# A change to a kernel

A Trainium2 kernel in raw Bass. Each change is traced through the code before it is run; then its result is given, and at the end why.

## The inputs

The reference program's inputs, by name, type and shape:

~~~text
x: float32 [2, 512, 128]
ctx_1024: float32 [2, 32, 128]
mask_BxS2_bk1: bool [2, 32]
mask_BxS2_bk0: bool [2, 32]
L0_xattn_Wq: float32 [128, 128]
L0_xattn_Wk: float32 [128, 128]
L0_xattn_Wv: float32 [128, 128]
L0_xattn_Wo: float32 [128, 128]
L0_ffn_gate_w: float32 [128, 8]
L0_ffn_sh_gate: float32 [128, 256]
L0_ffn_sh_up: float32 [128, 256]
L0_ffn_sh_down: float32 [256, 128]
L0_ffn_rt_gate: float32 [8, 128, 256]
L0_ffn_rt_up: float32 [8, 128, 256]
L0_ffn_rt_down: float32 [8, 256, 128]
L1_xattn_rms_scale: float32 [128]
L1_xattn_q_w: float32 [4, 128, 32]
L1_xattn_kv_w: float32 [2, 1, 128, 32]
L1_xattn_out_w: float32 [4, 32, 128]
L1_ffn_gate_w: float32 [128, 8]
L1_ffn_w1: float32 [8, 128, 512]
L1_ffn_b1: float32 [8, 512]
L1_ffn_w2: float32 [8, 512, 128]
L1_ffn_b2: float32 [8, 128]
~~~

## The kernel

This version passes the check below. Parts that the changes do not touch are left out, as marked.

~~~python
from contextlib import ExitStack
import numpy as np
import concourse.bass as bass
from concourse import mybir
ALU = mybir.AluOpType
ACT = mybir.ActivationFunctionType
F32 = mybir.dt.float32
F32R = mybir.dt.float32r
BF16 = mybir.dt.bfloat16
U8 = mybir.dt.uint8
U32 = mybir.dt.uint32
AX_X = mybir.AxisListType.X
P = 128
B, S, D = 2, 512, 128
T = S // P
SC = 32
H0, H1 = 16, 4
HD0, HD1 = D // H0, D // H1
E = 8
I0 = 256
C0 = I0 // P
F1 = 512
C1 = F1 // P
U0 = E + 1
W0C = 2 * I0 + C0 * D
W1C = F1 + C1 * D
RAW = 3
LAG0, LAG1 = 3, 3
EARLY = 5
HB, HR = 4, 4
N0, N1 = U0 * C0, E * C1
LN_EPS, RMS_EPS = 1e-5, 1e-6
MASKED0, MASKED1 = 3.0e38, 2.3819763e38
ATT0 = dict(stats=0, normed=1, turned=3, sub01=4, sub23=6, exp=7, sums=8, pt01=10, pt23=11, add=13, normed2=14,
            turned2=16, route=17)
ATT0_PE = dict(normed=2, scores01=3, scores23=5, probs01=9, probs23=10, out=12, normed2=15, logits=16)
ATT1 = [dict(y=2, add_y=4, normed=5, turned=7, rotate=8, softmax=10, exp=10, sums=11, pt=13, add=14, normed2=15,
             turned2=17, route=18, ct=21, b2c=22),
        dict(y=3, add_y=6, normed=8, turned=11, rotate=13, softmax=16, exp=17, sums=18, pt=21, add=24, normed2=26,
             turned2=29, route=32, ct=35, b2c=37)]
ATT1_PE = [dict(y=3, normed=6, queries=7, scores=9, probs=12, out=13, normed2=16, logits=17, weights=20, bias=21),
           dict(y=5, normed=10, queries=12, scores=15, probs=20, out=23, normed2=28, logits=30, weights=34, bias=36)]
PA_ = dict(ctxT=0, wkT=64, wvT=192, bm0s=320, bm0=336, wq=352, ident=480, woT=608, _end=736)
PA_KEYS = PA_["wq"]
PB_ = dict(qw=0, kw=128, vw=160, ow=192, rms=320, gate0=321, gate1=329, b1=337, bm1=369, bm1s=373,
           cosk=377, sink=409, iota=441, _end=449)
def two_moe_layers(nc, x, pack_a, pack_b, selectors, b2_rows, rope_q, ctx, masks, w0, w1, out):
    with ExitStack() as stack:
        def sb(name, shape, dt=F32):
            return stack.enter_context(nc.sbuf_tensor(name, shape, dt))
        def sem(name):
            return stack.enter_context(nc.semaphore(name))
        bank = [stack.enter_context(nc.psum_tensor(f"bank{i}", [P, 512], F32)) for i in range(8)]
        def tiles(ap):
            return ap.rearrange("p (t d) -> p t d", t=T)
        X = sb("X", [P, B, T, D])
        pa = sb("pa", [P, PA_["_end"]])
        pb = sb("pb", [P, PB_["_end"]])
        b2 = sb("b2", [2 * E, D])
        rope = sb("rope", [P, 2, S])
        ctx_sb = sb("ctx_sb", [B * SC, D])
        mask_u8 = sb("mask_u8", [1, 2, B * SC], U8)
        maskb = sb("maskb", [1, 2, B * SC], BF16)
        ones1 = sb("ones1", [1, P], BF16)
        neg_half = sb("neg_half", [P, T])
        KVbd = sb("KVbd", [P, 2, B, H0, SC])
        Kbd, Vbd = KVbd[:, 0], KVbd[:, 1]
        M0 = sb("M0", [P, B, 512])
        VW0 = sb("VW0", [P, B, 4, D])
        zT = sb("zT", [P, S])
        Sc = sb("Sc", [P, T, H0, SC])
        PT = KVbd[:].rearrange("p k b h s -> p (k b h s)").rearrange("p (t c q) -> p t c q", t=T, c=4)
        mx0 = sb("mx0", [P, T, H0])
        sm0 = sb("sm0", [P, T, H0])
        rs0 = sb("rs0", [P, T, H0])
        csq = sb("csq", [B * SC, D])
        cms = sb("cms", [B * SC, 1])
        cve = sb("cve", [B * SC, 1])
        crs = sb("crs", [B * SC, 1])
        mn = sb("mn", [B * SC, D])
        mnT = sb("mnT", [P, B * SC])
        rms1 = sb("rms1", [P, 1])
        wq1 = sb("wq1", [P, H1, HD1])
        wq1s = sb("wq1s", [P, H1, HD1])
        wk1 = sb("wk1", [P, H1, HD1])
        wk1s = sb("wk1s", [P, H1, HD1])
        wv1 = sb("wv1", [P, H1, HD1])
        kr = sb("kr", [P, 3, B, SC])
        Kbd1 = sb("Kbd1", [P, B, H1, SC])
        Vbd1 = sb("Vbd1", [P, B, H1, SC])
        VW1 = sb("VW1", [P, B, D])
        qr = sb("qr", [P, 2, S])
        S1 = sb("S1", [P, T * H1, SC])
        P1T = sb("P1T", [P, T, P])
        mx1 = sb("mx1", [P, T * H1])
        sm1 = sb("sm1", [P, T * H1])
        rs1 = sb("rs1", [P, T * H1])
        st = sb("st", [P, T, 6])
        mv = sb("mv", [P, T, 2])
        ve = sb("ve", [P, T])
        rstd = sb("rstd", [P, T])
        ZA = sb("ZA", [P, T, D])
        ZF = sb("ZF", [P, B, T, D])
        gates = sb("gates", [P, 2, 2, E], F32R)
        zhi = sb("zhi", [P, B, S], F32R)
        zlo = sb("zlo", [P, B, S], F32R)
        lg = sb("lg", [P, T, E])
        top = sb("top", [P, T, 8])
        ix = sb("ix", [P, T, 8], U32)
        ixf = sb("ixf", [P, T, 2])
        th = sb("th", [P, T])
        df = sb("df", [P, T])
        sc = sb("sc", [P, T, 2])
        oh = sb("oh", [P, T, E])
        oh2 = sb("oh2", [P, T, E])
        ohs = sb("ohs", [P, B, T, E])
        cmb = sb("cmb", [P, T, E])
        c16 = sb("c16", [P, T, 2 * E], F32R)
        cT16 = sb("cT16", [2 * E, B, S], F32R)
        selr = sb("selr", [2 * E, E, P], F32R)
        b2hi = sb("b2hi", [2 * E, D], F32R)
        b2lo = sb("b2lo", [2 * E, D], F32R)
        b2c = sb("b2c", [P, S])
        raw = sb("raw", [P, RAW, W1C])
        whi = sb("whi", [P, E * W1C], F32R)
        wlo = sb("wlo", [P, E * W1C], F32R)
        w0hi, w0lo = (w[:, 0:U0 * W0C].rearrange("p (u c) -> p u c", u=U0) for w in (whi, wlo))
        w1hi, w1lo = (w[:].rearrange("p (e c) -> p e c", e=E) for w in (whi, wlo))
        xm = sb("xm", [P, 2, T, D])
        xmhi = sb("xmhi", [P, 2, S], F32R)
        xmlo = sb("xmlo", [P, 2, S], F32R)
        sg = sb("sg", [P, 2, S])
        h = sb("h", [P, HB, S])
        hhi = sb("hhi", [P, HR, S], F32R)
        hlo = sb("hlo", [P, HR, S], F32R)
        yT = sb("yT", [P, S])
        cbs = sg
        ym = xm[:].rearrange("p k t d -> p k (t d)")
        sel = ym[0:2 * E].rearrange("p a b -> p (a b)")
        acc = sb("acc", [P, S])
        ident = pa[:, PA_["ident"]:PA_["ident"] + P]
        def a_(name, n):
            return pa[:, PA_[name]:PA_[name] + n]
        def b_(name, n):
            return pb[:, PB_[name]:PB_[name] + n]
        def over_rows(ap, n):
            return ap.unsqueeze(1).to_broadcast([ap.shape[0], n, ap.shape[1]])
        def over_cols(ap, n):
            return ap.unsqueeze(2).to_broadcast([ap.shape[0], ap.shape[1], n])
        names = """keys_in pa_in pb_in sel_in b2_in rope_in ctx_in mask_in out_stored
            const_set maskb_set kv0_psum kbd0_set m0_psum m0_set vbd0_set vw0_psum vw0_set
            csq_set cve_set crs_set mn_set mnT_psum mnT_set rms1_set wts1_set kv1_psum kr_parts kr_set kvbd1_set
            vw1_psum vw1_set sel_set b2hi_set b2lo_set
            stats_set aggr_set ve_set rstd_set za_set zf_set x_updated
            zaT_psum zaT_set s_psum mx0_set s_sub s_exp sm0_set rs0_set pT_psum pT_set o_psum
            zfT_psum zhi_set zlo_set gates_hi_set gates_set lg_psum lg_set top_set ix_set ixf_set oh_set th_set sc_set ohs_set
            yT_set yT_psum q_psum q_sin q_set l1_psum mx1_set s1_sub s1_exp sm1_set rs1_set p1_norm p1T_psum
            p1T_set o1_psum df_set sc1_set oh2_set ohw_set cmb_set c16hi_set c16_set cT_psum cT_set b2_psum b2c_set
            w0hi_set w1hi_set w_lo_set xm_set xmT_psum xmhi_set xmlo_set gu_psum silu_set h_set hhi_set hlo_set
            down0_done up_psum gelu_hi_set gelu_set hi1_set lo1_set down1_done cb_psum cbs_set ym_set acc_set
            accT_psum last_psum""".split()
        s = {n: sem(n) for n in names}
        x_in = [sem(f"x_in{g}") for g in range(B)]
        p_norm = [sem(f"p_norm{t}") for t in range(T)]
        w_in = [sem(f"w_in{i}") for i in range(RAW)]
        X_ORDER = [("a", 0), ("a", 1), ("f", 0), ("b", 0), ("f", 1), ("b", 1), ("o", 0), ("o", 1)]
        LN_ORDER = [("a", 0), ("A", 0), ("a", 1), ("A", 1), ("b", 0), ("B", 0), ("b", 1), ("B", 1)]
        def x_count(stage, g):
            return T * (X_ORDER.index((stage, g)) + 1)
        def ln_count(stage, g):
            return LN_ORDER.index((stage, g)) + 1
        def scores_bank(g, t):
            return bank[6 + t % 2 if g else 4 + t]
        def out_tile(g, t):
            return (bank[6] if g else bank[t])[:, t * D:(t + 1) * D]
        def last_bank(t):
            return bank[(6, 7, 5, 1)[t]]
        def r_count(layer, g):
            return layer * B + g + 1
        def gu_after(n):
            return 2 * C0 * ((n // E) * U0 + n % E + 2)
        def w1_free(e):
            units = min(U0, -(-(e + 1) * W1C // W0C))
            return N0 + units * C0
        W1_AT0 = {w1_free(e) - N0 + LAG0 + 1: e for e in range(E) if w1_free(e) - N0 + LAG0 + 1 < N0}
        W1_AT1 = {3 + 2 * k: e for k, e in enumerate(sorted(set(range(E)) - set(W1_AT0.values())))}
        def turns_masked(g, u, c):
            return u + 1 < U0 and c == 0
        def tick(*sides):
            for side in sides:
                next(side, None)
        x_d = x.rearrange("b (p t) d -> b p (t d)", t=T)
        out_d = out.rearrange("b (p t) d -> b p (t d)", t=T)
        block = stack.enter_context(nc.Block())
        @block.sync
        def _(sp):
            sp.dma_start(X[:, 0].rearrange("p t d -> p (t d)"), x_d[0]).then_inc(x_in[0], 16)
            sp.dma_start(pa[:, PA_KEYS:], pack_a[:, PA_KEYS:]).then_inc(s["pa_in"], 16)
            sp.wait_ge(s["pa_in"], 16)
            for w in range(U0 + E):
                if w == 2:
                    sp.dma_start(X[:, 1].rearrange("p t d -> p (t d)"), x_d[1]).then_inc(x_in[1], 16)
                if w >= RAW:
                    sp.wait_ge(s["w_lo_set"], w - RAW + 1)
                if w < U0:
                    sp.dma_start(raw[:, w % RAW, 0:W0C], w0[w]).then_inc(w_in[w % RAW], 16)
                else:
                    sp.dma_start(raw[:, w % RAW, :], w1[w - U0]).then_inc(w_in[w % RAW], 16)
            for g in range(B):
                parts = 1 if g == 0 else 2
                for k in range(parts):
                    n = T // parts
                    sp.wait_ge(s["x_updated"], x_count("o", g) - T + (k + 1) * n)
                    sp.dma_start(out_d[g][:, k * n * D:(k + 1) * n * D],
                                 X[:, g, k * n:(k + 1) * n].rearrange("p t d -> p (t d)")).then_inc(s["out_stored"], 16)
            sp.wait_ge(s["out_stored"], 16 * 3)
        @block.gpsimd
        def _(pool):
            nc.gpsimd.memset(neg_half[:], -0.5)
            nc.gpsimd.memset(ones1[:], 1.0).then_inc(s["const_set"], 1)
            pool.wait_ge(s["const_set"], 1)
            def power(stage, g):
                pool.wait_ge(s["ve_set"], ln_count(stage, g))
                nc.gpsimd.tensor_tensor(rstd[:], ve[:], neg_half[:], ALU.pow).then_inc(s["rstd_set"], 1)
            def context_power():
                pool.wait_ge(s["cve_set"], 1)
                nc.gpsimd.tensor_tensor(crs[:], cve[:], neg_half[0:B * SC, 0:1], ALU.pow).then_inc(s["crs_set"], 1)
            def weights_low(w):
                r = w % RAW
                if w < U0:
                    hi, lo, c = w0hi[:, w], w0lo[:, w], W0C
                    pool.wait_ge(s["w0hi_set"], w + 1)
                else:
                    hi, lo, c = w1hi[:, w - U0], w1lo[:, w - U0], W1C
                    pool.wait_ge(s["w1hi_set"], w - U0 + 1)
                pool.wait_ge(w_in[r], 16 * (w // RAW + 1))
                nc.gpsimd.tensor_tensor(lo, raw[:, r, 0:c], hi.bitcast(F32), ALU.subtract).then_inc(s["w_lo_set"], 1)
            def normalise0(g, t):
                pool.wait_ge(s["rs0_set"], g * T + t + 1)
                nc.gpsimd.tensor_tensor(Sc[:, t], Sc[:, t],
                                        over_cols(rs0[:, t], SC), ALU.mult).then_inc(p_norm[t], 1)
            def attention0(g):
                at = ATT0
                for k in range(max(at.values()) + 1):
                    if k == at["stats"]:
                        power("a", g)
                    if k == at["sums"]:
                        if g == 0:
                            weights_low(0)
                            weights_low(1)
                        for t in range(T if g else T - 1):
                            normalise0(g, t)
                        if g == 0:
                            context_power()
                            weights_low(2)
                    if k == at["add"]:
                        power("A", g)
                    yield
            def attention1(g):
                at = ATT1[g]
                for k in range(max(at.values()) + 1):
                    if k == at["add_y"]:
                        power("b", g)
                    if k == at["rotate"]:
                        pool.wait_ge(s["q_sin"], g + 1)
                        nc.gpsimd.tensor_tensor(qr[:, 0], qr[:, 0], qr[:, 1], ALU.add).then_inc(s["q_set"], 1)
                    if k == at["add"]:
                        power("B", g)
                    yield
            def mask_x(n):
                g, e = divmod(n, E)
                if n == 0:
                    pool.wait_ge(s["sel_set"], 1)
                pool.wait_ge(s["ohs_set"], g + 1)
                if n >= 2:
                    pool.wait_ge(s["xmT_psum"], n - 1)
                nc.gpsimd.tensor_tensor(xm[:, n % 2], ZF[:, g], over_cols(ohs[:, g, :, e], D),
                                        ALU.mult).then_inc(s["xm_set"], 1)
            def add_y(n):
                g, e = divmod(n, E)
                pool.wait_ge(s["ym_set"], n + 1)
                if e == 0:
                    pool.wait_ge(s["b2c_set"], g + 1)
                    if g:
                        pool.wait_ge(s["accT_psum"], g)
                else:
                    pool.wait_ge(s["acc_set"], n)
                nc.gpsimd.tensor_tensor(acc[:], ym[:, n % 2], b2c[:] if e == 0 else acc[:],
                                        ALU.add).then_inc(s["acc_set"], 1)
            for _ in attention0(0):
                pass
            for w in range(3, EARLY):
                weights_low(w)
            mask_x(0)
# ... lines 295 to 306 left out
            for g in range(B):
                for e in range(E):
                    for c in range(C1):
                        tick(*beside[1 + g:])
                        if c == C1 - 1 and g * E + e >= 1:
                            add_y(g * E + e - 1)
                        if g == 0 and e * C1 + c in W1_AT1:
                            weights_low(U0 + W1_AT1[e * C1 + c])
        @block.scalar
        def _(act):
# ... lines 317 to 323 left out
            def copy(out_, in_):
                return nc.scalar.activation(out_, in_, ACT.Copy)
            def attention0(g):
                at = ATT0
                for k in range(max(at.values()) + 1):
                    if k == at["turned"]:
                        act.wait_ge(s["zaT_psum"], g + 1)
                        if g:
                            act.wait_ge(s["s_psum"], T * g)
                        copy(zT[:], bank[6][:]).then_inc(s["zaT_set"], 1)
                        if g == 0:
                            weights0_high(0)
                            weights0_high(1)
                    if k == at["exp"]:
                        for t in range(T):
                            if g == 0 and t == T - 1:
                                setup_products()
                                weights0_high(2)
                            act.wait_ge(s["s_sub"], g * T + t + 1)
                            nc.scalar.activation(Sc[:, t], Sc[:, t], ACT.Exp).then_inc(s["s_exp"], 1)
                        if g:
                            nc.scalar.preload_act_table(ACT.Silu)
                    for kk, t0 in ((at["pt01"], 0), (at["pt23"], 2)):
                        if k == kk:
                            for t in (t0, t0 + 1):
# ... lines 349 to 351 left out
                                copy(PT[:, t], tiles(scores_bank(g, t)[:])).then_inc(s["pT_set"], 1)
                    if k == at["add"] and g == 0:
                        act.wait_ge(s["mnT_psum"], 1)
                        copy(mnT[:], bank[4][:, 0:B * SC]).then_inc(s["mnT_set"], 1)
# ... lines 356 to 369 left out
            def attention1(g):
                at = ATT1[g]
                for k in range(max(at.values()) + 1):
                    if k == at["y"]:
# ... lines 374 to 376 left out
                        copy(yT[:], bank[4][:]).then_inc(s["yT_set"], 1)
                    if k == at["turned"]:
                        act.wait_ge(s["zaT_psum"], B + g + 1)
                        if g:
# ... lines 381 to 383 left out
                        copy(zT[:], bank[7][:]).then_inc(s["zaT_set"], 1)
                    if k == at["exp"]:
                        act.wait_ge(s["s1_sub"], g + 1)
                        nc.scalar.activation(S1[:], S1[:], ACT.Exp).then_inc(s["s1_exp"], 1)
                        nc.scalar.preload_act_table(ACT.Gelu if g else ACT.Silu)
                    if k == at["pt"]:
                        act.wait_ge(s["p1T_psum"], g + 1)
                        if g:
                            act.wait_ge(s["o1_psum"], g)
                        copy(P1T[:], tiles(bank[7][:])).then_inc(s["p1T_set"], 1)
                    if k == at["turned2"]:
                        act.wait_ge(s["zfT_psum"], r_count(1, g))
# ... lines 396 to 409 left out
            def masked_high(n):
                act.wait_ge(s["xmT_psum"], n + 1)
                if n >= 2:
                    act.wait_ge(s["gu_psum"], gu_after(n - 2))
                copy(xmhi[:, n % 2], bank[5][:]).then_inc(s["xmhi_set"], 1)
            def hidden_high(i):
                act.wait_ge(s["h_set"], i + 1)
                if i >= HR:
                    act.wait_ge(s["down0_done"], i - HR + 1)
                copy(hhi[:, i % HR], h[:, i % HB]).then_inc(s["hhi_set"], 1)
            def weights1_high(e):
                w = U0 + e
                act.wait_ge(w_in[w % RAW], 16 * (w // RAW + 1))
                act.wait_ge(s["down0_done"], w1_free(e))
                copy(w1hi[:, e], raw[:, w % RAW, :]).then_inc(s["w1hi_set"], 1)
            def weights0_high(w):
                act.wait_ge(w_in[w % RAW], 16 * (w // RAW + 1))
                copy(w0hi[:, w], raw[:, w % RAW, 0:W0C]).then_inc(s["w0hi_set"], 1)
            def folded_keys(b):
                act.wait_ge(s["m0_psum"], b + 1)
                copy(M0[:, b], bank[b][:]).then_inc(s["m0_set"], 1)
            def copy_weights(n):
                act.wait_ge(s["cb_psum"], n + 1)
                if n >= 2:
                    act.wait_ge(s["ym_set"], n - 1)
                copy(cbs[:, n % 2], bank[5][:]).then_inc(s["cbs_set"], 1)
            def setup_products():
                folded_keys(1)
                for b in range(B):
                    act.wait_ge(s["vw0_psum"], b + 1)
                    copy(VW0[:, b], tiles(bank[2 + b][:])).then_inc(s["vw0_set"], 1)
            def setup_later():
                act.wait_ge(s["sel_in"], 16)
                copy(selr[:].rearrange("k e p -> k (e p)"), sel).then_inc(s["sel_set"], 1)
                act.wait_ge(s["b2_in"], 16)
                copy(b2hi[:], b2[:]).then_inc(s["b2hi_set"], 1)
# ... lines 446 to 468 left out
            for g in range(B):
                for e in range(E):
                    for c in range(C1):
                        j = g * N1 + e * C1 + c
                        tick(*beside[1 + g:])
                        act.wait_ge(s["up_psum"], j + 1)
                        if j >= HB:
                            act.wait_ge(s["lo1_set"], j - HB + 1)
                        else:
                            act.wait_ge(s["hlo_set"], B * N0 - HB + j + 1)
                        bias = pb[:, PB_["b1"] + e * C1 + c:PB_["b1"] + e * C1 + c + 1]
                        nc.scalar.activation(h[:, j % HB], bank[j % 3][:], ACT.Gelu, bias=bias).then_inc(s["gelu_set"], 1)
                        if j % 2:
                            if j >= HR:
                                act.wait_ge(s["down1_done"], j - HR + 1)
                            else:
                                act.wait_ge(s["down0_done"], B * N0 - HR + j + 1)
                            nc.scalar.activation(hhi[:, j % HR], bank[j % 3][:], ACT.Gelu,
                                                 bias=bias).then_inc(s["gelu_hi_set"], 1)
                        if c == 0 and g * E + e:
# ... lines 489 to 493 left out
        def _(dve):
            v = nc.vector
            def statistics(stage, g, added=False):
                n = ln_count(stage, g)
                for t in range(T + 1 if added else T):
                    if added and t < T:
                        dve.wait_ge(s["o_psum"], g * T + t + 1)
                        v.tensor_tensor(X[:, g, t], X[:, g, t], out_tile(g, t),
                                        ALU.add).then_inc(s["x_updated"], 1)
                    if added and t:
                        dve.wait_ge(s["x_updated"], x_count("a", g) - T + t)
# ... lines 505 to 511 left out
                if stage == "b":
                    v.tensor_scalar(ve[:], mv[:, :, 1], 1.0 + RMS_EPS, RMS_EPS * LN_EPS, ALU.mult,
                                    ALU.add).then_inc(s["ve_set"], 1)
                else:
                    v.tensor_scalar(ve[:], mv[:, :, 1], LN_EPS, None, ALU.add).then_inc(s["ve_set"], 1)
            def normalise(stage, g, out_):
                dve.wait_ge(s["rstd_set"], ln_count(stage, g))
                for t in range(T):
                    v.tensor_scalar(out_[:, t], X[:, g, t], mv[:, t, 0:1], rstd[:, t:t + 1], ALU.subtract,
                                    ALU.mult).then_inc(s["za_set" if stage in "ab" else "zf_set"], 1)
            def setup0():
                dve.wait_ge(s["mask_in"], 16)
                for k, fill in enumerate((MASKED0, MASKED1)):
                    last = v.tensor_scalar(maskb[:, k], mask_u8[:, k], -1.0, fill, ALU.add, ALU.mult)
                last.then_inc(s["maskb_set"], 1)
                dve.wait_ge(s["kv0_psum"], 1)
                blocks_of_keys(0)
            def blocks_of_keys(b):
                v.tensor_tensor(Kbd[:, b], over_rows(bank[7][:, b * SC:(b + 1) * SC], H0),
                                over_cols(a_("bm0s", H0), SC), ALU.mult).then_inc(s["kbd0_set"], 1)
            def setup0_rest():
                blocks_of_keys(1)
                for b in range(B):
                    last = v.tensor_tensor(Vbd[:, b], over_rows(bank[7][:, (B + b) * SC:(B + b + 1) * SC], H0),
                                           over_cols(a_("bm0", H0), SC), ALU.mult)
                last.then_inc(s["vbd0_set"], 1)
            def setup1_weights():
# ... lines 539 to 542 left out
                dve.wait_ge(s["csq_set"], 2)
                v.tensor_scalar(cve[:], cms[:], 1.0 / D, RMS_EPS, ALU.mult, ALU.add).then_inc(s["cve_set"], 1)
                dve.wait_ge(s["pb_in"], 16)
                both = b_("gate0", 2 * E).rearrange("p (l e) -> p l e", l=2)
                v.tensor_copy(gates[:, :, 0], both).then_inc(s["gates_hi_set"], 1)
                dve.wait_ge(s["gates_hi_set"], 1)
                v.tensor_tensor(gates[:, :, 1], both, gates[:, :, 0].bitcast(F32),
                                ALU.subtract).then_inc(s["gates_set"], 1)
                v.tensor_scalar(rms1[:], b_("rms", 1), 1.0, None, ALU.add).then_inc(s["rms1_set"], 1)
                dve.wait_ge(s["rms1_set"], 1)
                q4 = b_("qw", P).rearrange("p (h d) -> p h d", h=H1)
                half = HD1 // 2
                v.tensor_scalar(wq1[:], q4, rms1[:], None, ALU.mult)
                v.tensor_scalar(wq1s[:, :, 0:half], q4[:, :, half:HD1], rms1[:], None, ALU.mult)
                v.tensor_scalar(wq1s[:, :, half:HD1], q4[:, :, 0:half], rms1[:], None, ALU.mult)
                kw = b_("kw", HD1)
                v.tensor_scalar(wk1[:], over_rows(kw, H1), rms1[:], None, ALU.mult)
                v.tensor_scalar(wk1s[:, :, 0:half], over_rows(kw[:, half:HD1], H1), rms1[:], None, ALU.mult)
                v.tensor_scalar(wk1s[:, :, half:HD1], over_rows(kw[:, 0:half], H1), rms1[:], None, ALU.mult)
                v.tensor_scalar(wv1[:], over_rows(b_("vw", HD1), H1), rms1[:], None,
                                ALU.mult).then_inc(s["wts1_set"], 1)
            def setup1_keys():
# ... lines 565 to 568 left out
                dve.wait_ge(s["kr_parts"], 1)
                v.tensor_tensor(kr[:, 2], kr[:, 0], kr[:, 1], ALU.add).then_inc(s["kr_set"], 1)
                for b in range(B):
                    v.tensor_tensor(Vbd1[:, b], over_rows(kv[:, 2, b], H1), over_cols(b_("bm1", H1), SC), ALU.mult)
                dve.wait_ge(s["kr_set"], 1)
                for b in range(B):
                    last = v.tensor_tensor(Kbd1[:, b], over_rows(kr[:, 2, b], H1), over_cols(b_("bm1s", H1), SC),
                                           ALU.mult)
                last.then_inc(s["kvbd1_set"], 1)
            def add_x(g, src):
                v.tensor_tensor(X[:, g], X[:, g], tiles(src), ALU.add).then_inc(s["x_updated"], T)
            def split_rows(layer, g):
                n = r_count(layer, g)
                dve.wait_ge(s["zhi_set"], n)
                v.tensor_tensor(zlo[:, g], bank[7][:], zhi[:, g].bitcast(F32), ALU.subtract).then_inc(s["zlo_set"], 1)
# ... lines 584 to 602 left out
            def less_maximum0(g, t):
                n = g * T + t
                dve.wait_ge(s["s_psum"], n + 1)
                scores = scores_bank(g, t)[:].rearrange("p (h s) -> p h s", h=H0)
                v.reduce_max(mx0[:, t], scores, AX_X).then_inc(s["mx0_set"], 1)
                dve.wait_ge(s["mx0_set"], n + 1)
                if g:
                    dve.wait_ge(s["pT_psum"], (g - 1) * T + t + 1)
                v.tensor_tensor(Sc[:, t], scores, over_cols(mx0[:, t], SC), ALU.subtract).then_inc(s["s_sub"], 1)
            def sums0(g, t):
                n = g * T + t
                dve.wait_ge(s["s_exp"], n + 1)
                v.reduce_sum(sm0[:, t], Sc[:, t], AX_X).then_inc(s["sm0_set"], 1)
                dve.wait_ge(s["sm0_set"], n + 1)
                if g:
                    dve.wait_ge(p_norm[t], g)
                v.reciprocal(rs0[:, t], sm0[:, t]).then_inc(s["rs0_set"], 1)
            def attention0(g):
                at = ATT0
                for k in range(max(at.values()) + 1):
                    if k == at["stats"]:
                        dve.wait_ge(x_in[g], 16)
                        statistics("a", g)
                        if g == 0:
                            setup0()
                    if k == at["normed"]:
                        if g:
                            dve.wait_ge(s["zaT_psum"], g)
# ... lines 631 to 636 left out
                    if k == at["sub23"]:
# ... lines 638 to 641 left out
                        less_maximum0(g, 3)
                    if k == at["sums"]:
                        for t in range(0 if g else 2, T):
                            sums0(g, t)
                        if g == 0:
                            dve.wait_ge(s["rs0_set"], T)
                            v.tensor_tensor(Sc[:, T - 1], Sc[:, T - 1], over_cols(rs0[:, T - 1], SC),
                                            ALU.mult).then_inc(p_norm[T - 1], 1)
                            setup1_weights()
                    if k == at["add"]:
                        if g == 0:
                            dve.wait_ge(s["crs_set"], 1)
                            v.tensor_scalar(mn[:], ctx_sb[:], crs[:], None, ALU.mult).then_inc(s["mn_set"], 1)
                            statistics("A", g, added=True)
                        else:
# ... lines 657 to 659 left out
                            statistics("A", g)
                    if k == at["normed2"]:
                        normalise("A", g, ZF[:, g])
                        if g == 0:
# ... lines 664 to 666 left out
                    if k == at["route"]:
                        route(0, g)
                        dve.wait_ge(s["th_set"], r_count(0, g))
                        v.tensor_scalar(sc[:, :, 0], th[:], 0.5, 0.5, ALU.mult, ALU.add).then_inc(s["sc_set"], 1)
                        dve.wait_ge(s["sc_set"], g + 1)
                        dve.wait_ge(s["oh_set"], r_count(0, g))
                        v.tensor_tensor(ohs[:, g], oh[:], over_cols(sc[:, :, 0], E), ALU.mult).then_inc(s["ohs_set"], 1)
                    yield
            def attention1(g):
                at = ATT1[g]
                for k in range(max(at.values()) + 1):
                    if k == at["add_y"]:
                        dve.wait_ge(s["yT_psum"], g + 1)
                        add_x(g, bank[6][:])
                        dve.wait_ge(s["x_updated"], x_count("f", g))
                        statistics("b", g)
                    if k == at["normed"]:
                        dve.wait_ge(s["zaT_psum"], B + g)
                        normalise("b", g, ZA)
                    if k == at["rotate"]:
                        dve.wait_ge(s["q_psum"], 2 * g + 1)
                        dve.wait_ge(s["rope_in"], 16)
                        if g:
                            dve.wait_ge(s["l1_psum"], g)
                        v.tensor_tensor(qr[:, 0], bank[6][:], rope[:, 0], ALU.mult)
                        dve.wait_ge(s["q_psum"], 2 * g + 2)
                        v.tensor_tensor(qr[:, 1], bank[7][:], rope[:, 1], ALU.mult).then_inc(s["q_sin"], 1)
                    if k == at["softmax"]:
                        dve.wait_ge(s["l1_psum"], g + 1)
                        logits = bank[6][:].rearrange("p (n s) -> p n s", s=SC)
                        v.reduce_max(mx1[:], logits, AX_X).then_inc(s["mx1_set"], 1)
                        dve.wait_ge(s["mx1_set"], g + 1)
                        if g:
                            dve.wait_ge(s["p1T_psum"], g)
                        v.tensor_tensor(S1[:], logits, over_cols(mx1[:], SC), ALU.subtract).then_inc(s["s1_sub"], 1)
                    if k == at["sums"]:
                        dve.wait_ge(s["s1_exp"], g + 1)
                        v.reduce_sum(sm1[:], S1[:], AX_X).then_inc(s["sm1_set"], 1)
                        dve.wait_ge(s["sm1_set"], g + 1)
                        v.reciprocal(rs1[:], sm1[:]).then_inc(s["rs1_set"], 1)
                        dve.wait_ge(s["rs1_set"], g + 1)
                        v.tensor_tensor(S1[:], S1[:], over_cols(rs1[:], SC), ALU.mult).then_inc(s["p1_norm"], 1)
                    if k == at["add"]:
                        dve.wait_ge(s["o1_psum"], g + 1)
                        add_x(g, bank[6][:])
                        dve.wait_ge(s["x_updated"], x_count("b", g))
                        statistics("B", g)
                    if k == at["normed2"]:
                        dve.wait_ge(s["xm_set"], (g + 1) * E)
                        normalise("B", g, ZF[:, g])
# ... lines 717 to 719 left out
                    if k == at["route"]:
# ... lines 721 to 723 left out
                        dve.wait_ge(s["th_set"], r_count(1, g))
                        v.tensor_scalar(sc[:, :, 0], th[:], 0.5, 0.5, ALU.mult, ALU.add)
                        v.tensor_scalar(sc[:, :, 1], th[:], -0.5, 0.5, ALU.mult, ALU.add).then_inc(s["sc1_set"], 1)
                        dve.wait_ge(s["sc1_set"], g + 1)
                        dve.wait_ge(s["oh2_set"], g + 1)
                        v.tensor_tensor(oh[:], oh[:], over_cols(sc[:, :, 0], E), ALU.mult)
                        v.tensor_tensor(oh2[:], oh2[:], over_cols(sc[:, :, 1], E), ALU.mult).then_inc(s["ohw_set"], 1)
                        dve.wait_ge(s["ohw_set"], g + 1)
                        v.tensor_tensor(cmb[:], oh[:], oh2[:], ALU.add).then_inc(s["cmb_set"], 1)
                        dve.wait_ge(s["cmb_set"], g + 1)
                        if g:
# ... lines 735 to 740 left out
            def last_add():
                for t in range(T):
                    dve.wait_ge(s["last_psum"], t + 1)
                    v.tensor_tensor(X[:, 1, t], X[:, 1, t], last_bank(t)[:, 0:D],
                                    ALU.add).then_inc(s["x_updated"], 1)
            def masked_low(n):
                dve.wait_ge(s["xmhi_set"], n + 1)
                if n >= 2:
                    dve.wait_ge(s["gu_psum"], gu_after(n - 2))
                v.tensor_tensor(xmlo[:, n % 2], bank[5][:], xmhi[:, n % 2].bitcast(F32),
                                ALU.subtract).then_inc(s["xmlo_set"], 1)
            def hidden_low(i):
                dve.wait_ge(s["hhi_set"], i + 1)
                if i >= HR:
                    dve.wait_ge(s["down0_done"], i - HR + 1)
                v.tensor_tensor(hlo[:, i % HR], h[:, i % HB], hhi[:, i % HR].bitcast(F32),
                                ALU.subtract).then_inc(s["hlo_set"], 1)
            for _ in attention0(0):
# ... lines 759 to 763 left out
            for g in range(B):
                for u in range(U0):
                    for c in range(C0):
# ... lines 767 to 769 left out
                        dve.wait_ge(s["gu_psum"], 2 * i + 2)
                        if i >= HB:
                            dve.wait_ge(s["hhi_set"], i - HB + 1)
                            dve.wait_ge(s["hlo_set"], i - HB + 1)
                        v.tensor_tensor(h[:, i % HB], sg[:, i % 2], bank[2 * (i % 2) + 1][:],
                                        ALU.mult).then_inc(s["h_set"], 1)
                        if turns_masked(g, u, c):
# ... lines 777 to 780 left out
            def weigh_y(n):
                dve.wait_ge(s["down1_done"], C1 * (n + 1))
                dve.wait_ge(s["cbs_set"], n + 1)
                if n >= 2:
                    dve.wait_ge(s["acc_set"], n - 1)
                v.tensor_tensor(ym[:, n % 2], bank[3 + n % 2][:], cbs[:, n % 2], ALU.mult).then_inc(s["ym_set"], 1)
            for g in range(B):
                for e in range(E):
                    for c in range(C1):
                        j = g * N1 + e * C1 + c
                        tick(*beside[1 + g:])
                        dve.wait_ge(s["gelu_set"], j + 1)
                        if j >= HR:
                            dve.wait_ge(s["down1_done"], j - HR + 1)
                        else:
                            dve.wait_ge(s["down0_done"], B * N0 - HR + j + 1)
                        if j % 2:
                            dve.wait_ge(s["gelu_hi_set"], j // 2 + 1)
                        else:
                            v.tensor_copy(hhi[:, j % HR], h[:, j % HB]).then_inc(s["hi1_set"], 1)
                            dve.wait_ge(s["hi1_set"], j // 2 + 1)
                        v.tensor_tensor(hlo[:, j % HR], h[:, j % HB], hhi[:, j % HR].bitcast(F32),
                                        ALU.subtract).then_inc(s["lo1_set"], 1)
                        if c == LAG1 and g * E + e:
                            weigh_y(g * E + e - 1)
                        if g == 1 and e == 2 and c == 2:
# ... lines 807 to 811 left out
        def _(pe):
            mm, tr = nc.tensor.matmul, nc.tensor.transpose
            def product(out_, hi, lo, xhi, xlo, start, stop):
                mm(out_, hi, xhi, start=start, stop=False)
                mm(out_, hi, xlo, start=False, stop=False)
                return mm(out_, lo, xhi, start=False, stop=stop)
            def transpose_tiles(dst, src, rows_set=None, n=0):
                for t in range(T):
                    if rows_set:
                        pe.wait_ge(s[rows_set], (n - 1) * T + t + 1)
                    last = tr(dst[:, t * P:(t + 1) * P], src[:, t], ident)
                return last
            def scores0(g, t):
                if g and t >= 2:
                    pe.wait_ge(s["s_sub"], g * T + t - 1)
                elif g == 0 and t == 3:
                    pe.wait_ge(s["vbd0_set"], 1)
                elif g and t == 1:
                    pe.wait_ge(s["zlo_set"], g)
                o = scores_bank(g, t)[:]
                mm(o, zT[:, t * P:(t + 1) * P], M0[:, g], start=True, stop=False)
                mm(o, ones1[:], over_rows(maskb[:, 0, g * SC:(g + 1) * SC], H0), start=False,
                   stop=True).then_inc(s["s_psum"], 1)
            def transpose_probs0(g, t):
                pe.wait_ge(p_norm[t], g + 1)
                if t < 2 or g == 0:
                    pe.wait_ge(s["s_sub"], g * T + T)
                else:
                    pe.wait_ge(s["pT_set"], g * T + t - 1)
                for c in range(4):
                    last = tr(scores_bank(g, t)[:, c * P:(c + 1) * P], Sc[:, t, 4 * c:4 * c + 4].rearrange("p h s -> p (h s)"), ident)
                last.then_inc(s["pT_psum"], 1)
            def output0(g, t):
                pe.wait_ge(s["vw0_set"], B)
                pe.wait_ge(s["m0_set"], B)
                pe.wait_ge(s["pT_set"], g * T + t + 1)
                if g and t == 0:
                    pe.wait_ge(s["pT_set"], (g + 1) * T)
                for c in range(4):
                    last = mm(out_tile(g, t), PT[:, t, c], VW0[:, g, c], start=(c == 0),
                              stop=(c == 3))
                last.then_inc(s["o_psum"], 1)
            def logits(layer, g):
                n = r_count(layer, g)
                pe.wait_ge(s["zlo_set"], n)
                pe.wait_ge(s["gates_set"], 1)
                pe.wait_ge(s["x_updated"], x_count("b" if layer else "a", g))
                for t in range(T):
                    hi, lo = (z[:, g, t * P:(t + 1) * P] for z in (zhi, zlo))
                    o = bank[6][:, 2 * t * E:2 * (t + 1) * E]
                    mm(o, hi, gates[:, layer].rearrange("p k e -> p (k e)"), start=True, stop=False)
                    last = mm(o[:, 0:E], lo, gates[:, layer, 0], start=False, stop=True)
                last.then_inc(s["lg_psum"], 1)
            def attention0(g):
                at = ATT0_PE
                for k in range(max(at.values()) + 1):
                    if k == 0 and g == 1:
# ... lines 869 to 873 left out
                        last.then_inc(s["vw1_psum"], 1)
                    if k == at["normed"]:
                        if g:
                            pe.wait_ge(s["vw1_set"], 1)
# ... lines 878 to 902 left out
                    if k == at["out"]:
                        for t in range(0 if g else 2, T):
                            output0(g, t)
                        if g == 0:
                            context1()
                    if k == at["normed2"]:
                        transpose_tiles(bank[7], ZF[:, g], "zf_set", r_count(0, g)).then_inc(s["zfT_psum"], 1)
                    if k == at["logits"]:
                        logits(0, g)
                    yield
            def keep_busy(n, idle=bank[5]):
                for _ in range(n):
                    mm(idle[:], ones1[:], over_rows(ones1[:], T), start=True, stop=True)
            def setup0_keys():
                pe.wait_ge(s["keys_in"], 16)
                mm(bank[7][:, 0:B * SC], a_("wkT", D), a_("ctxT", B * SC), start=True, stop=True)
                mm(bank[7][:, B * SC:2 * B * SC], a_("wvT", D), a_("ctxT", B * SC), start=True,
                   stop=True).then_inc(s["kv0_psum"], 1)
                fold_keys(0)
            def fold_keys(b):
                pe.wait_ge(s["pa_in"], 16)
                pe.wait_ge(s["kbd0_set"], b + 1)
                mm(bank[b][:], a_("wq", D), Kbd[:, b].rearrange("p h s -> p (h s)"), start=True,
                   stop=True).then_inc(s["m0_psum"], 1)
            def fold_values():
                pe.wait_ge(s["vbd0_set"], 1)
                for b in range(B):
                    for c in range(4):
                        last = mm(bank[2 + b][:, c * D:(c + 1) * D],
                                  Vbd[:, b, 4 * c:4 * c + 4].rearrange("p h s -> p (h s)"), a_("woT", D),
                                  start=True, stop=True)
                    last.then_inc(s["vw0_psum"], 1)
            def context1():
                pe.wait_ge(s["mn_set"], 1)
                tr(bank[4][:, 0:B * SC], mn[:], ident[0:B * SC, 0:B * SC]).then_inc(s["mnT_psum"], 1)
                pe.wait_ge(s["mnT_set"], 1)
                pe.wait_ge(s["wts1_set"], 1)
                for k, w in enumerate((wk1, wk1s, wv1)):
                    last = mm(bank[5][:, k * B * SC:(k + 1) * B * SC], w[:].rearrange("p h d -> p (h d)"), mnT[:],
                              start=True, stop=True)
                last.then_inc(s["kv1_psum"], 1)
            def attention1(g):
                at = ATT1_PE[g]
                for k in range(max(at.values()) + 1):
                    if k == at["y"]:
# ... lines 948 to 954 left out
                        last.then_inc(s["yT_psum"], 1)
                    if k == at["normed"]:
                        transpose_tiles(bank[7], ZA, "za_set", B + g + 1).then_inc(s["zaT_psum"], 1)
                    if k == at["queries"]:
# ... lines 959 to 964 left out
                    if k == at["scores"]:
                        pe.wait_ge(s["q_set"], g + 1)
                        for t in range(T):
                            o = bank[6][:, t * P:(t + 1) * P]
                            mm(o, qr[:, 0, t * P:(t + 1) * P], Kbd1[:, g].rearrange("p h s -> p (h s)"), start=True,
                               stop=False)
                            last = mm(o, ones1[:], over_rows(maskb[:, 1, g * SC:(g + 1) * SC], H1), start=False,
                                      stop=True)
                        last.then_inc(s["l1_psum"], 1)
                    if k == at["probs"]:
                        pe.wait_ge(s["p1_norm"], g + 1)
                        for t in range(T):
                            last = tr(bank[7][:, t * P:(t + 1) * P],
                                      S1[:, t * H1:(t + 1) * H1].rearrange("p h s -> p (h s)"), ident)
                        last.then_inc(s["p1T_psum"], 1)
                    if k == at["out"]:
                        pe.wait_ge(s["p1T_set"], g + 1)
                        for t in range(T):
                            last = mm(bank[6][:, t * D:(t + 1) * D], P1T[:, t], VW1[:, g], start=True, stop=True)
                        last.then_inc(s["o1_psum"], 1)
                    if k == at["normed2"]:
                        transpose_tiles(bank[7], ZF[:, g], "zf_set", r_count(1, g)).then_inc(s["zfT_psum"], 1)
                    if k == at["logits"]:
# ... lines 988 to 1000 left out
            def spread_weights(n):
                g, e = divmod(n, E)
                pe.wait_ge(s["cT_set"], g + 1)
                if n:
                    pe.wait_ge(s["cbs_set"], n)
                else:
                    pe.wait_ge(s["sel_set"], 1)
                    pe.wait_ge(s["xmlo_set"], B * E)
                mm(bank[5][:], selr[:, e], cT16[:, g], start=True, stop=True).then_inc(s["cb_psum"], 1)
            def transpose_sum():
                pe.wait_ge(s["acc_set"], E)
                pe.wait_ge(s["b2c_set"], B)
                for t in range(T):
                    last = tr(bank[6][:, t * P:(t + 1) * P], acc[:, t * P:(t + 1) * P], ident)
                last.then_inc(s["accT_psum"], 1)
            def last_sum():
                pe.wait_ge(s["x_updated"], x_count("o", 0))
                pe.wait_ge(s["gelu_set"], B * N1)
                pe.wait_ge(s["gelu_hi_set"], B * N1 // 2)
                pe.wait_ge(s["cbs_set"], B * E)
                pe.wait_ge(s["acc_set"], B * E - 1)
                for t in range(T):
                    mm(last_bank(t)[:, 0:D], acc[:, t * P:(t + 1) * P], ident, start=True, stop=False)
                pe.wait_ge(s["ym_set"], B * E)
                for t in range(T):
                    mm(last_bank(t)[:, 0:D], ym[:, (B * E - 1) % 2, t * P:(t + 1) * P], ident, start=False,
                       stop=True).then_inc(s["last_psum"], 1)
            def transpose_masked(n):
                pe.wait_ge(s["xm_set"], n + 1)
                if n:
                    pe.wait_ge(s["xmlo_set"], n)
                else:
                    pe.wait_ge(s["kvbd1_set"], 1)
                transpose_tiles(bank[5], xm[:, n % 2]).then_inc(s["xmT_psum"], 1)
            def down0(i):
                g, r = divmod(i, N0)
                u, c = divmod(r, C0)
                pe.wait_ge(s["hlo_set"], i + 1)
                if r == 0 and g:
                    pe.wait_ge(s["yT_set"], g)
                o = 2 * I0 + c * D
                product(bank[4][:], w0hi[:, u, o:o + D], w0lo[:, u, o:o + D], hhi[:, i % HR], hlo[:, i % HR],
                        r == 0, r == N0 - 1).then_inc(s["down0_done"], 1)
            def down1(j):
                n, c = divmod(j, C1)
                pe.wait_ge(s["lo1_set"], j + 1)
                if c == 0:
                    if n >= 2:
                        pe.wait_ge(s["ym_set"], n - 1)
                    elif n == 1:
                        pe.wait_ge(s["yT_set"], B)
                o = F1 + c * D
                e = n % E
                product(bank[3 + n % 2][:], w1hi[:, e, o:o + D], w1lo[:, e, o:o + D], hhi[:, j % HR], hlo[:, j % HR],
                        c == 0, c == C1 - 1).then_inc(s["down1_done"], 1)
            pe.wait_ge(s["const_set"], 1)
# ... lines 1057 to 1062 left out
            for g in range(B):
                for u in range(U0):
                    for c in range(C0):
# ... lines 1066 to 1082 left out
                        if turns_masked(g, u, c):
                            transpose_masked(g * E + u)
                        if i >= LAG0:
                            down0(i - LAG0)
                        if i:
                            tick(beside[g])
            for g in range(B):
                for e in range(E):
                    for c in range(C1):
# ... lines 1092 to 1103 left out
                        product(bank[j % 3][:], w1hi[:, e, c * P:(c + 1) * P], w1lo[:, e, c * P:(c + 1) * P], zhi[:, g],
                                zlo[:, g], True, True).then_inc(s["up_psum"], 1)
                        if j < LAG0:
                            down0(B * N0 - LAG0 + j)
                        if c == 0 and n:
                            spread_weights(n - 1)
                        if j >= LAG1:
                            down1(j - LAG1)
                        if g == 1 and e == 2 and c == 1:
                            transpose_sum()
                        tick(*beside[1 + g:])
            spread_weights(B * E - 1)
            for j in range(B * N1 - LAG1, B * N1):
                down1(j)
            last_sum()
def kernel(**inputs):
# ... lines 1120 to 1124 left out
    bm0 = (o[:, None] // HD0 == np.arange(H0)[None, :]).astype(f32)
    bm1 = (o[:, None] // HD1 == np.arange(H1)[None, :]).astype(f32)
    half = HD1 // 2
    timescale = (10000.0 ** (2.0 / HD1 * np.arange(half))).astype(f32)
    lane = o % HD1
    sign = np.where(lane < half, -1.0, 1.0).astype(f32)
    def rotation(pos):
        radians = pos.astype(f32)[None, :] / timescale[lane % half][:, None]
        return np.cos(radians).astype(f32), (np.sin(radians) * sign[:, None]).astype(f32)
# ... lines 1134 to 1137 left out
    def cols(parts, layout):
        whole = np.concatenate([np.asarray(p_, f32).reshape(parts[0].shape[0], -1) for p_ in parts], axis=1)
        assert whole.shape[1] == layout["_end"]
        return whole
    ctx = a["ctx_1024"].reshape(B * SC, D)
    pack_a = cols([ctx.T, a["L0_xattn_Wk"].T, a["L0_xattn_Wv"].T, bm0 * f32(HD0 ** -0.5), bm0, a["L0_xattn_Wq"],
                   np.eye(P, dtype=f32), a["L0_xattn_Wo"].T], PA_)
    qw = a["L1_xattn_q_w"].transpose(1, 0, 2).reshape(D, H1 * HD1)
    kvw = a["L1_xattn_kv_w"][:, 0]
    pack_b = cols([qw, kvw[0], kvw[1], a["L1_xattn_out_w"].reshape(H1 * HD1, D), a["L1_xattn_rms_scale"][:, None],
                   a["L0_ffn_gate_w"], a["L1_ffn_gate_w"], a["L1_ffn_b1"].reshape(E, C1, P).transpose(2, 0, 1), bm1,
                   bm1 * f32(HD1 ** -0.5), cosk, sink, np.tile(np.arange(E, dtype=f32), (P, 1))], PB_)
# ... lines 1150 to 1154 left out
    def rows(w, c):
        return w.reshape(c, P, -1).transpose(1, 0, 2).reshape(P, -1)
# ... lines 1157 to 1162 left out
    for name, v in dict(x=a["x"], pack_a=pack_a, pack_b=pack_b, selectors=selectors, b2_rows=b2_rows, rope_q=rope_q, ctx=ctx, masks=masks,
# ... lines 1164 to 1166 left out
        args.append(nc.dram_tensor(f"in_{name}", v.shape, mybir.dt.from_np(v.dtype), kind="ExternalInput").ap())
    out = nc.dram_tensor("out_0", (B, S, D), F32, kind="ExternalOutput").ap()
# ... lines 1169 to 1172 left out
~~~

## The check

Each version is built for the chip and then run in the instruction-level simulator with its race detector on. The run must end, and the outputs must be finite and agree with the reference within bounds. A version can fail by a data race, a semaphore race, a deadlock, NaN or inf, wrong values, a read of memory that it has not written, or a refusal by the build. The simulator fills memory that was never written with NaN and refuses most reads of bytes that still belong to an earlier tile.

## Change 1, to the kernel above

~~~diff
--- before.py
+++ after.py
@@ -25,18 +25,18 @@
 W0C = 2 * I0 + C0 * D
 W1C = F1 + C1 * D
 RAW = 3
-LAG0, LAG1 = 3, 3
+LAG0, LAG1 = 4, 3
 EARLY = 5
-HB, HR = 4, 4
+HB, HR = 3, 6
 N0, N1 = U0 * C0, E * C1
 LN_EPS, RMS_EPS = 1e-5, 1e-6
 MASKED0, MASKED1 = 3.0e38, 2.3819763e38
 ATT0 = dict(stats=0, normed=1, turned=3, sub01=4, sub23=6, exp=7, sums=8, pt01=10, pt23=11, add=13, normed2=14,
             turned2=16, route=17)
 ATT0_PE = dict(normed=2, scores01=3, scores23=5, probs01=9, probs23=10, out=12, normed2=15, logits=16)
-ATT1 = [dict(y=2, add_y=4, normed=5, turned=7, rotate=8, softmax=10, exp=10, sums=11, pt=13, add=14, normed2=15,
+ATT1 = [dict(y=3, add_y=4, normed=5, turned=7, rotate=8, softmax=10, exp=10, sums=11, pt=13, add=14, normed2=15,
              turned2=17, route=18, ct=21, b2c=22),
-        dict(y=3, add_y=6, normed=8, turned=11, rotate=13, softmax=16, exp=17, sums=18, pt=21, add=24, normed2=26,
+        dict(y=4, add_y=6, normed=8, turned=11, rotate=13, softmax=16, exp=17, sums=18, pt=21, add=24, normed2=26,
              turned2=29, route=32, ct=35, b2c=37)]
 ATT1_PE = [dict(y=3, normed=6, queries=7, scores=9, probs=12, out=13, normed2=16, logits=17, weights=20, bias=21),
            dict(y=5, normed=10, queries=12, scores=15, probs=20, out=23, normed2=28, logits=30, weights=34, bias=36)]
@@ -89,9 +89,10 @@
         Kbd1 = sb("Kbd1", [P, B, H1, SC])
         Vbd1 = sb("Vbd1", [P, B, H1, SC])
         VW1 = sb("VW1", [P, B, D])
-        qr = sb("qr", [P, 2, S])
-        S1 = sb("S1", [P, T * H1, SC])
-        P1T = sb("P1T", [P, T, P])
+        later = Sc[:].rearrange("p t h s -> p (t h s)")
+        qr = later[:, 0:2 * S].rearrange("p (k s) -> p k s", k=2)
+        S1 = later[:, 2 * S:3 * S].rearrange("p (n s) -> p n s", s=SC)
+        P1T = later[:, 3 * S:4 * S].rearrange("p (t q) -> p t q", t=T)
         mx1 = sb("mx1", [P, T * H1])
         sm1 = sb("sm1", [P, T * H1])
         rs1 = sb("rs1", [P, T * H1])
~~~

### Trace

1. Hunks in order.
- `LAG0, LAG1 = 3, 3` to `4, 3`: how far `down0` trails on the PE queue, and the keys of `W1_AT0`.
- `HB, HR = 4, 4` to `3, 6`: ring depths of `h` (3) and of `hhi`/`hlo` (6), with every `% HB`, `% HR` and wait built on them.
- `ATT1[0]["y"]` 2 to 3 and `ATT1[1]["y"]` 3 to 4: the step at which Scalar copies bank 4 into `yT`.
- `qr`, `S1`, `P1T` stop being tensors and become views of `Sc`.

2. Shapes and space. `Sc` has 4·16·32 = 2048 floats per partition, so `later` is [P, 2048]. `qr` takes 0:1024 (`Sc` t=0,1), `S1` 1024:1536 (t=2) as 16×32, and `P1T` 1536:2048 (t=3) as 4×128. The three views are disjoint and contiguous, and `Sc` is created above them. Uses such as `qr[:, 0, t * P:(t + 1) * P]` and `S1[:, t * H1:(t + 1) * H1].rearrange(...)` suit the views, as the existing `PT` view is used. Space: −8192 bytes for three tensors, −2048 for `h`, +8192 for the two longer rings, so 2048 bytes less.

3. Can a `Sc` access of layer 0, g=1, still be open when `qr` is written? The last `Sc` readers are the transposes of `transpose_probs0(1, t)`, followed on the PE queue by `last.then_inc(s["pT_psum"], 1)`. Vector writes `qr` only after `dve.wait_ge(s["q_psum"], 2 * g + 1)`. The query products stand later on the PE queue, and the Trainium skill's TensorE page states that matmuls start and complete in program order, a transpose being a matmul in transpose mode. So `q_psum` covers the transposes. Before them, Pool's `normalise0` writes are covered by `pe.wait_ge(p_norm[t], g + 1)`, and Scalar's exp by `s_exp`, then `sm0_set`, then `rs0_set`. Vector's sum of `Sc` is behind `sm0_set`. The whole chain precedes the `qr` write.

4. `S1` and `P1T`. `S1` is first written after `dve.wait_ge(s["l1_psum"], g + 1)`, later still on the PE queue. `P1T` is written by Scalar after `act.wait_ge(s["p1T_psum"], g + 1)`, again after every `Sc` transpose. Does anything of layer 0 write `Sc` afterwards? `attention0(1)` is the last user, and its accesses are the ones just ordered. Between g=0 and g=1 of layer 1 the old waits stay: `l1_psum` for `qr`, `p1T_psum` for `S1`, `o1_psum` for `P1T`. Every view is written before its first read: `qr[:, 0]` and `qr[:, 1]` by Vector before Pool's add behind `q_sin`, `S1` by the subtract, `P1T` by the copy.

5. Rings in phase 0, N0 = 18, 36 indices. `h` write i=3 goes to slot 0 and waits `hhi_set` ≥ 1 and `hlo_set` ≥ 1, so both readers of `h` index 0 are done. i=20: slot 2, last used by 17, waits ≥ 18. i=35: slot 2, waits ≥ 33, index 32. Good. `hidden_high(6)` goes to slot 0 and waits `down0_done` ≥ 1, index 0; `hidden_high(35)`, slot 5, waits 30, index 29. `hidden_low` has the same numbers.

6. Does a depth of 3 block Vector on itself? `h` write i needs `hidden_low(i-3)` earlier on Vector's queue. The calls of `hidden_low` and `hidden_high` in the phase-0 loops are left out; the printed lines do not show a trail as long as three, and no fault can be derived there. For the PE side, `hhi` i needs `down0(i-6)`, which PE issues in iteration i-2, ahead of the product for i. No cycle.

7. Change of phase. For j<3, `act.wait_ge(s["hlo_set"], B * N0 - HB + j + 1)` gives 34, 35, 36, the indices 33, 34, 35 in slots 0, 1, 2; 36 is a multiple of 3, so slots agree. `hlo_set` implies `hhi_set`, so Scalar's read of `h` is also past. For j<6 the `hhi` wait is 31+j: indices 30 to 35 in slots 0 to 5, as 36 is a multiple of 6. Are these increments ever produced? The main loop reaches `down0(31)` at i=35; `if j < LAG0: down0(B * N0 - LAG0 + j)` issues 32, 33, 34, 35 at j=0..3. So j=2 needs `down0(32)`, issued at j=0, and j=5 needs `down0(35)`, issued at j=3. No index is missed or doubled.

8. Phase 1 steady state. `gelu` j=3 waits `lo1_set` ≥ 1, j=63 waits ≥ 61; Vector's copy of `h` into `hhi` precedes the subtract through `hi1_set`. `hhi` j=6 waits `down1_done` ≥ 1, j=63 waits 58, index 57, slot 3 = 63%6. PE issues `down1(j-3)` in iteration j, so a slot six back is freed in iteration j-3. `weigh_y` at Vector's j=4n+3 needs `down1(4n-1)`, from PE iteration 4n+2, while the `lo1` of that iteration is already issued. No loop of waits closes with `h` at depth 3.

9. `y` in group 0. `down0(17)` now lands in PE iteration i=21. `if i: tick(beside[g])` at its end runs k=3 there (i=18 is k=0), so PE's `y=3` comes after `down0(17)`. Scalar's copy at k=3 waits for that result; its exact wait is left out. `down0(18)` at i=22 does `pe.wait_ge(s["yT_set"], g)` before overwriting bank 4. Scalar needs no PE work beyond `down0(17)`, so its step ends; Vector's `add_y=4` follows.

10. `y` in group 1. `down0(35)` is at j=3, Scalar's copy at tick 4 (j=4), PE's `y=5` at the end of j=5. `down1(4)`, the first write of bank 4 in phase 1, is at j=7 behind `pe.wait_ge(s["yT_set"], B)`. Scalar reaches tick 4 after `gelu(3)`, which needs `lo1(0)`. It ends.

11. Later ticks with the smaller `h` ring: PE probs 20 needs Vector's sums 18, which need Scalar's exp 17, which needs Vector's softmax 16 and PE scores 15. PE at the end of iteration k has needed the hidden-layer work only up to index k-3 (`lo1(k-3)`, `gelu(k-3)`), so consumers can stand at tick k+1. The other steps keep the same distance.

12. `W1_AT0`. W1C = 1024, W0C = 768, units 2, 3, 4, 6, 7, 8, 9, 9. Keys `2·units + 5` are 9, 11, 13, 17, then 19 and more: experts 0 to 3, the same set as with 8, 10, 12, 16. Expert 0 at i=27 waits `down0_done` ≥ 22, `down0(21)` at i=25; expert 3 at i=35 waits 30, `down0(29)` at i=33. Expert 4 at j=3 waits 32, issued at i=35; expert 5 at j=5 waits 34, issued at j=1; experts 6 and 7 at j=7 and 9 wait 36. Pool uses the same tables.

13. Weighing. No fault is derived. The riskiest new access is Vector's `qr` write onto `Sc`, closed by `dve.wait_ge(s["q_psum"], 2 * g + 1)` with PE completing in order. What remains open is the left-out placing of the hidden-layer splits in phase 0, which could only turn into a deadlock. A pass is forecast.

Verdict before the run: it passes the check (chance of passing: 86 in 100).

### Result

The version passed the check.

## Why change 1 passed

A near version was refused by the build:

~~~text
AssertionError: ran out of SBUF while allocating tensor yT (dt.float32[128, 512]); need 2048B, have 288B (base=229056, top=229344)
  line 1169, in kernel: two_moe_layers(nc, *args, out)
  line 136, in two_moe_layers: yT = sb("yT", [P, S])
  line 50, in sb: return stack.enter_context(nc.sbuf_tensor(name, shape, dt))
~~~

From that version to this one:

~~~diff
--- before.py
+++ after.py
@@ -28,5 +28,5 @@
 LAG0, LAG1 = 4, 3
 EARLY = 5
-HB, HR = 4, 6
+HB, HR = 3, 6
 N0, N1 = U0 * C0, E * C1
 LN_EPS, RMS_EPS = 1e-5, 1e-6
@@ -90,7 +90,8 @@
         Vbd1 = sb("Vbd1", [P, B, H1, SC])
         VW1 = sb("VW1", [P, B, D])
-        qr = sb("qr", [P, 2, S])
-        S1 = sb("S1", [P, T * H1, SC])
-        P1T = sb("P1T", [P, T, P])
+        later = Sc[:].rearrange("p t h s -> p (t h s)")
+        qr = later[:, 0:2 * S].rearrange("p (k s) -> p k s", k=2)
+        S1 = later[:, 2 * S:3 * S].rearrange("p (n s) -> p n s", s=SC)
+        P1T = later[:, 3 * S:4 * S].rearrange("p (t q) -> p t q", t=T)
         mx1 = sb("mx1", [P, T * H1])
         sm1 = sb("sm1", [P, T * H1])
~~~

The rule that decides the near version is in the message: `yT` needed 2048 bytes per partition at `base=229056` with `top=229344`, so 288 were left. `acc`, another 2048, comes after it, so that layout would end at 233152, which is 3808 too many.

From that version to this one, `qr` (4096), `S1` (2048) and `P1T` (2048) become views of `Sc`, and `HB` 4 to 3 takes 2048 from `h`. That is 10240 fewer, an end of 222912 and 6432 bytes spare. The views alone would end at 224960 and fit. `HB` alone would end at 231104 and not fit (neither was run).

The easiest break is then reuse of `Sc`. Vector's first write into it is behind `dve.wait_ge(s["q_psum"], 2 * g + 1)`, and PE matmuls complete in program order (a skill page), so layer 0's transposes have read `Sc` by then, given that the left-out query products follow them on the PE queue. `l1_psum` and `p1T_psum` guard `S1` and `P1T` likewise.

On a chip. No chip run of this version is shown, and a pass in the simulator leaves that open.

The trace in hindsight. The forecast was right. Steps 3 and 4 decided it, closing the reuse of `Sc`; step 2's net saving of 2048 bytes recounts correctly (8192 + 2048 − 8192).

No step's conclusion is found false. One phrase in step 10 is wrong: `down1(4)` is not the first write of bank 4 in phase 1, because `down0(32)` to `down0(35)` write it at j=0 to 3; it is the first write after them, so the wait on `yT_set` still stands where it must. Recounted: ring waits 34 to 36 and 31+j, `down0(35)` at j=3, and keys 9, 11, 13, 17, with experts 4 to 7 at 3, 5, 7, 9.

Left-out lines carry part of step 3 (the query products and their `q_psum`), step 6 (the calls of `hidden_low` and `hidden_high`), step 9 (the contents of `beside`), step 11 (the wait before each up product) and step 12 (where phase 0 uses `W1_AT0`). The pass settles, for the simulator, step 6's open doubt about a deadlock with three slots of `h`.

To carry over. When deeper rings are paid for by turning buffers into views of an earlier one, add up the bytes of both sides, then check that the wait before each view's first write follows the old buffer's last reader on an engine that completes in order.
